# A change to a kernel

A Trainium2 kernel in raw Bass. Each change is traced through the code before it is run; then its result is given, and at the end why.

## The inputs

From the reference program:

~~~python
kernel_name = 'mk_gnn_resnorm_d2_gnn_r16_3ba587'
~~~

The reference program's inputs, by name, type and shape:

~~~text
x: float32 [625, 512]
src: int32 [20625]
dst: int32 [20625]
edge_type_2: int32 [20625]
L0_gnn_W: float32 [512, 512]
L0_gnn_b: float32 [512]
L0_gnn_gamma: float32 [512]
L0_gnn_beta: float32 [512]
L1_gnn_basis1: float32 [30, 512, 512]
L1_gnn_att1: float32 [2, 30]
L1_gnn_gate_w1: float32 [2, 512, 1]
L1_gnn_root1: float32 [512, 512]
L1_gnn_bias1: float32 [512]
L1_gnn_basis2: float32 [30, 512, 512]
L1_gnn_att2: float32 [2, 30]
L1_gnn_gate_w2: float32 [2, 512, 1]
L1_gnn_root2: float32 [512, 512]
L1_gnn_bias2: float32 [512]
~~~

## The kernel

This version passes the check below. Parts that the changes do not touch are left out, as marked.

~~~python
from contextlib import ExitStack
import numpy as np
import concourse.bass as bass
from concourse import mybir
F32 = mybir.dt.float32
F32R = mybir.dt.float32r
F16 = mybir.dt.float16
BF16 = mybir.dt.bfloat16
U16 = mybir.dt.uint16
I32 = mybir.dt.int32
ALU = mybir.AluOpType
ACT = mybir.ActivationFunctionType
AX = mybir.AxisListType
P = 128
N = 625
D = 512
E = 20625
NB = 30
R = 2
PC = 125
NC = N // PC
KC = D // P
N2 = N + 1
HALF = ((0, 320), (320, N2 - 320))
T = -(-E // P)
G = 6
NG = T // G
W = 32
WIN = R * W
BW = N - 1 + W
ROWS = T // 2
MAXW = -(-N // W)
assert T == NG * G and T == 2 * ROWS and G % 2 == 0
KB = 4
PB = NB * KB
CH = 8
SUB = 4
RING = 4
OH = 6
WBLK = 6
EPS = 1e-5
def gnn_block(nc, x, src, dst, etype, W0, b0, gamma, beta,
              basis1, att1, gate1, root1, bias1, basis2, att2, gate2, root2, bias2, out):
    ctx = ExitStack()
    def sem(name):
        return ctx.enter_context(nc.semaphore(name))
    def sb(name, shape, dt, scope=ctx):
        return scope.enter_context(nc.sbuf_tensor(name, shape, dt))
    def share(*phases):
        def length(tensors):
            return sum(int(np.prod(shape[1:])) * (2 if dt in (F16, BF16, U16) else 4) for _, shape, dt in tensors)
# ... lines 52 to 63 left out
    with ctx:
        reg_r = share([("basis_ring", [P, RING, SUB, D], F32)], [("res", [PC, NC, D], F32)])
        ring, res = reg_r["basis_ring"], reg_r["res"]
# ... lines 67 to 74 left out
        w0_raw, xw, rows_i, BB = (reg_b[n] for n in ("w0_raw", "xw", "rows_i", "BB"))
# ... lines 76 to 87 left out
        xT_full, xT_lo, xT_hi, z, AT, dinv_b, diag, root1_raw, x_sum, root1_lo, root1_hi, zg = (
            reg_z[n] for n in ("xT_full", "xT_lo", "xT_hi", "z", "AT", "dinv_b", "diag", "root1_raw", "x_sum", "root1_lo", "root1_hi", "zg"))
# ... lines 90 to 93 left out
        w0T_full, w0T_lo, w0T_hi, hf, r1T, root2_raw, root2_lo, root2_hi = (
            reg_q[n] for n in ("w0T_full", "w0T_lo", "w0T_hi", "hf", "r1T", "root2_raw", "root2_lo", "root2_hi"))
# ... lines 96 to 100 left out
        ident = sb("ident", [P, P], F32)
        ident16 = sb("ident16", [P, P], BF16)
        iota_f = sb("iota_f", [P, 640], F16)
        ones_r = sb("ones_r", [PC, P], F32R)
        ones_f = sb("ones_f", [P, P], F32)
# ... lines 106 to 111 left out
        attp = sb("attp", [PB, 2, R], F32)
        mask4 = sb("mask4", [PB, KB], F32)
        S = sb("S", [PB, 2, SUB, 32], F32)
        gw = sb("gw", [P, 2, KC, R], F32)
        gw_hl = sb("gw_hl", [P, 2, KC, 2, R], F32R)
        pair_sum = sb("pair_sum", [2 * R, R], F32)
# ... lines 118 to 129 left out
        psM = ctx.enter_context(nc.psum_tensor("psM", [P, 4, 512], F32))
        psE = ctx.enter_context(nc.psum_tensor("psE", [P, 2, 512], F32))
        psW = ctx.enter_context(nc.psum_tensor("psW", [P, 2, 512], F32))
        rows_set = sem("rows_set")
        edges_in, att_in = sem("edges_in"), sem("att_in")
        x_in, w0_in, small_in = sem("x_in"), sem("w0_in"), sem("small_in")
        root1_in, root2_in, bias2_in = sem("root1_in"), sem("root2_in"), sem("bias2_in")
        basis_in = [sem(f"basis_in{i}") for i in range(RING)]
        basis_used = sem("basis_used")
        w_hi, w_lo = sem("w_hi"), sem("w_lo")
        w_moved = [sem(f"w_moved{i}") for i in range(2)]
        consts = sem("consts")
# ... lines 142 to 144 left out
        ident_in = sem("ident_in")
# ... lines 146 to 156 left out
        in_lo, in_hi = sem("in_lo"), sem("in_hi")
# ... lines 158 to 175 left out
        def use(name, by):
            uses[name] = len(releaser)
            releaser.append(by)
# ... lines 179 to 194 left out
        NBB = -(-NC * R * NC // 4)
# ... lines 196 to 204 left out
        for L in range(2):
# ... lines 206 to 218 left out
        def bank(name):
            return psM[:, uses[name] % 4, :]
        def wait_full(eng, name):
            eng.wait_ge(main_full, uses[name] + 1)
        def release(ins, name, by):
            assert releaser[uses[name]] == by
            ins.then_inc(free_act if by == "act" else free_dve, 1)
        def wait_free(pe, name):
            before = uses[name] - 4
            if before >= 0:
                by = releaser[before]
                pe.wait_ge(free_act if by == "act" else free_dve, releaser[:before + 1].count(by))
        def natural(ap):
            return ap.rearrange("p (k c u) -> p c u k", k=KB, c=KC)
        def in_q(ap):
            return ap.rearrange("p (c u k) -> p c u k", k=KB, c=KC)
        def q_as_natural(ap):
            return ap.rearrange("p (c u k) -> p k c u", k=KB, c=KC)
        def w_block(L, kc):
            b = L * KC + kc
            return w03[:, b % WBLK] if b % WBLK < 4 else w45[:, b % WBLK - 4]
        FIRST_LATE = 2 * (WBLK - KC) + CH
        def edge_rows(eng, a, v):
            whole = E // (2 * P)
            eng.dma_start(rows_i[0:whole, a], v[0:whole * 2 * P].rearrange("(t h e) -> t h e", h=2, e=P)) \
                .then_inc(edges_in, 16)
            eng.dma_start(rows_i[whole:ROWS, a].rearrange("t h e -> t (h e)")[:, 0:E - whole * 2 * P],
                          v[whole * 2 * P:E].rearrange("(t e) -> t e", t=1)).then_inc(edges_in, 16)
        block = ctx.enter_context(nc.Block())
        @block.sync
        def _(sp):
            sp.wait_ge(rows_set, 3)
            edge_rows(sp, 1, dst)
            for L, a in enumerate((att1, att2)):
                for r in range(R):
                    sp.dma_start(attp[:, L, r], a[r].unsqueeze(1).broadcast_to([NB, KB]),
                                 allow_slow_non_contiguous=True).then_inc(att_in, 16)
            def load(n):
                L, c, g = n // (CH * SUB), n // SUB % CH, n % SUB
                if n >= RING:
                    sp.wait_ge(basis_used, n - RING + 1)
                rows = (basis1, basis2)[L].rearrange("b (k c j g) o -> (b k) c g j o", k=KB, c=CH, j=4, g=SUB)
                sp.dma_start(ring[0:PB, n % RING], rows[:, c, g]).then_inc(basis_in[n % RING], 16)
            def move(cc):
                L, c = cc // CH, cc % CH
                sp.wait_ge(w_lo, cc + 1)
                if L * KC + c // 2 >= WBLK:
                    sp.wait_ge(main_full, uses[("Z", 0, NC - 1, R - 1)] + 1)
                elif L * KC + c // 2 >= 4:
                    sp.wait_ge(adj_used, T)
                for r in range(R):
                    for j in range(4):
                        sp.dma_start(w_block(L, c // 2)[64 * (c % 2) + 16 * j:64 * (c % 2) + 16 * j + 16, r]
                                     .bitcast(F32),
                                     stage[32 * j + 16 * r:32 * j + 16 * r + 16, cc % 2].bitcast(F32)
                                     ).then_inc(w_moved[cc % 2], 16)
            for n in range(2 * CH * SUB):
                load(n)
                if n >= SUB and n % SUB == SUB - 1 and n // SUB <= FIRST_LATE:
                    move(n // SUB - 1)
            for cc in range(FIRST_LATE, 2 * CH):
                move(cc)
            for c in range(NC):
                sp.wait_ge(o_ready, c + 1)
                sp.dma_start(out.rearrange("(c p) o -> p c o", p=PC)[:, c], xs[:, c]).then_inc(out_done, 16)
            sp.wait_ge(out_done, 16 * NC)
        @block.gpsimd
        def _(pool):
            chained = [0]
            def link(ins):
                chained[0] += 1
                ins.then_inc(pchain, 1)
                pool.wait_ge(pchain, chained[0])
# ... lines 292 to 296 left out
            nc.gpsimd.affine_select(out=ident[:], in_=ident[:], compare_op=ALU.not_equal, fill=1.0, base=0,
                                    pattern=[[-1, P]], channel_multiplier=1).then_inc(consts, 1)
            nc.gpsimd.iota(iota_f[:], pattern=[[1, 640]], base=0, channel_multiplier=0,
                           allow_small_or_imprecise_dtypes=True).then_inc(consts, 1)
            nc.gpsimd.memset(mhalf[:], -0.5).then_inc(consts, 1)
            nc.gpsimd.memset(ones_f[:], 1.0).then_inc(consts, 1)
            nc.gpsimd.memset(BB[:, NC * R * N:].bitcast(F32), 0.0).then_inc(consts, 1)
            nc.gpsimd.memset(B[:], 0).then_inc(consts, 1)
            def diff(g):
                n = min(G, T - g * G)
                if g >= 2:
                    pool.wait_ge(win_ready, g - 1)
                nc.gpsimd.tensor_tensor(
                    oh_diff[:, g % 2, 0:n * WIN].rearrange("p (t w) -> p t w", t=n),
                    iota_f[:, 0:WIN].unsqueeze(1).broadcast_to([P, n, WIN]),
                    key[:, g * G:g * G + n].unsqueeze(2).broadcast_to([P, n, WIN]),
                    ALU.subtract).then_inc(diff_ready, 1)
            pool.wait_ge(consts, 6)
            pool.wait_ge(key_ready, 1)
            diff(0)
# ... lines 317 to 328 left out
            def small(dst_ap, src_ap):
                pool.dma_start(dst_ap, src_ap, allow_slow_non_contiguous=True).then_inc(small_in, 16)
# ... lines 331 to 338 left out
            def inverse_root(t, width, by=rstd_ready):
                nc.gpsimd.tensor_tensor(t, t, mhalf[0:t.shape[0], 0:width], ALU.pow).then_inc(by, 1)
# ... lines 341 to 361 left out
        def _(pe):
            last = [None]
            def mm3(o, l_hi, l_lo, r_hi, r_lo, start, stop):
                nc.tensor.matmul(o, l_hi, r_hi, start=start, stop=False)
                nc.tensor.matmul(o, l_hi, r_lo, start=False, stop=False)
                last[0] = nc.tensor.matmul(o, l_lo, r_hi, start=False, stop=stop)
            def done():
                last[0].then_inc(main_full, 1)
            def basis(cc):
                L = cc // CH
                if cc == 0:
                    pe.wait_ge(ident_in, 2)
                if cc >= 2:
                    pe.wait_ge(w_lo, cc - 1)
                for g in range(SUB):
                    n = cc * SUB + g
                    pe.wait_ge(basis_in[n % RING], 16 * (n // RING + 1))
                    for j in range(4):
                        m = nc.tensor.matmul(psW[32 * j:32 * j + 32, cc % 2, :], S[:, L, g, :],
                                             ring[0:PB, n % RING, j, :], start=(g == 0), stop=(g == SUB - 1))
                    m.then_inc(basis_used, 1)
            pe.wait_ge(consts, 4)
            pe.wait_ge(rows_ready, 1)
            for a in range(3):
                wait_free(pe, ("edge", a))
                for h in range(2):
                    last[0] = nc.tensor.transpose(bank(("edge", a))[:, h * ROWS:(h + 1) * ROWS], rows_f[:, a, h, :],
# ... lines 389 to 407 left out
            for k in range(KC):
                wait_free(pe, ("w0T", k))
                for o in range(KC):
                    last[0] = nc.tensor.transpose(bank(("w0T", k))[:, o * P:(o + 1) * P],
                                                  w0_raw[:, o, k * P:(k + 1) * P], ident[:])
                done()
            def xw_chunk(c):
                pe.wait_ge(in_lo, NC + KC)
                wait_free(pe, ("xw", c))
                for k in range(KC):
                    n = slice(c * PC, (c + 1) * PC)
                    mm3(bank(("xw", c))[0:PC, :], xT_hi[:, k, n], xT_lo[:, k, n], w0T_hi[:, k], w0T_lo[:, k],
                        k == 0, k == KC - 1)
                done()
            for g in range(NG):
                pe.wait_ge(win_ready, g + 1)
                if g >= 2:
                    pe.wait_ge(win_added, g - 1)
                n = min(G, T - g * G)
                for j in range(n):
# ... lines 428 to 430 left out
                        m = nc.tensor.matmul(psE[0:PC, g % 2, c * WIN:(c + 1) * WIN],
                                             oh_src[:, t % OH, c * PC:(c + 1) * PC],
                                             oh_win[:, g % 2, j * WIN:(j + 1) * WIN],
                                             start=(j == 0 and c == 0), stop=(j == n - 1 and c == NC - 1),
                                             skip_group_check=True)
                    m.then_inc(adj_used, 1)
                if g >= 12 and (g - 12) < NC:
                    xw_chunk(g - 12)
                if g % 4 == 3:
                    basis(g // 4)
            more = nc.values_load(more_i[0:1, 0:1], engines=[mybir.EngineType.PE], min_val=0, max_val=N // W)
            with pe.If(more > 0):
                with pe.Fori(0, more) as r:
                    with pe.Fori(0, T) as t:
                        pe.wait_ge(gen_ready, r * T + t + 1)
                        for c in range(NC):
                            m = nc.tensor.matmul(psE[0:PC, 0, c * WIN:(c + 1) * WIN], oh_src[:, 0, c * PC:(c + 1) * PC],
                                                 oh_win[:, 0, 0:WIN], start=(c == 0), stop=(c == NC - 1),
                                                 skip_group_check=True)
                        m.then_inc(gen_used, 1)
            basis(6)
            pe.wait_ge(at_ready, 1)
            wait_free(pe, "deg")
            for c in range(NC):
                for s in range(NC):
                    last[0] = nc.tensor.matmul(bank("deg")[0:PC, 2 * c:2 * c + 2], AT[:, s, c * PC:(c + 1) * PC],
                                               ones_r[:, 0:2], start=(s == 0), stop=(s == NC - 1))
            done()
            basis(7)
            pe.wait_ge(diag_ready, 1)
            for h, (c0, c1) in enumerate(((0, 4), (4, NC))):
                wait_free(pe, ("dinv", h))
                for c in range(c0, c1):
                    last[0] = nc.tensor.matmul(bank(("dinv", h))[:, (c - c0) * PC:(c - c0 + 1) * PC], ones_f[0:PC, :],
                                               diag[:, c, :], start=True, stop=True)
# ... lines 466 to 494 left out
                pe.wait_ge(x1_ready, c + 1)
                wait_free(pe, ("x1T", c))
                for k in range(KC):
                    last[0] = nc.tensor.transpose(bank(("x1T", c))[:, k * PC:(k + 1) * PC],
                                                  xs[:, c, k * P:(k + 1) * P], ident[0:PC, 0:PC])
                done()
            basis(10)
            pe.wait_ge(root_ready, KC)
            for f in range(KC):
                for h, (a, n) in enumerate(HALF):
                    wait_free(pe, ("root1", f, h))
                    if (f, h) == (0, 0):
                        pe.wait_ge(t_ready, NC)
                    for k in range(KC):
                        mm3(bank(("root1", f, h))[:, 0:n], root1_hi[:, k, f * P:(f + 1) * P], root1_lo[:, k, f * P:(f + 1) * P],
                            hlT[:, 0, k, a:a + n], hlT[:, 1, k, a:a + n], k == 0, k == KC - 1)
                    done()
            for cc in range(11, 14):
                basis(cc)
            def gates_and_z(L):
                if L == 1:
                    pe.wait_ge(t_ready, NC + 2 * KC)
                else:
                    pe.wait_ge(gw_ready, 1)
                for h, (a, n) in enumerate(HALF):
                    wait_free(pe, ("gate_rows", L, h))
                    for k in range(KC):
                        for i in range(2):
                            last[0] = nc.tensor.matmul(bank(("gate_rows", L, h))[0:2 * R, 0:n],
                                                       gw_hl[:, L, k].rearrange("p i r -> p (i r)"),
                                                       hlT[:, i, k, a:a + n], start=(k + i == 0),
                                                       stop=(k == KC - 1 and i == 1))
                    done()
                for b in range(2):
                    pe.wait_ge(w_moved[b], 128 * (CH // 2) * (L + 1))
                for c in range(NC):
                    n = slice(c * PC, (c + 1) * PC)
                    for r in range(R):
                        wait_free(pe, ("Z", L, c, r))
                        for k in range(KC):
                            w = w_block(L, k)
                            mm3(bank(("Z", L, c, r))[0:PC, :], hlT[:, 0, k, n], hlT[:, 1, k, n], w[:, r, 0], w[:, r, 1],
                                k == 0, k == KC - 1)
                        done()
                        if (c, r) == (0, 0):
                            pe.wait_ge(gate_rows_ready, 2 * (L + 1))
                            wait_free(pe, ("gate", L))
                            for d in range(NC):
                                last[0] = nc.tensor.matmul(bank(("gate", L))[0:PC, R * d:R * d + R],
                                                           gate_rows[:, d * PC:(d + 1) * PC], pair_sum[:],
                                                           start=True, stop=True)
                            done()
            gates_and_z(0)
            basis(14)
            for f in range(KC):
                for h, (a, n) in enumerate(HALF):
                    wait_free(pe, ("h", f, h))
                    for d in range(NC):
                        if f == 0 and h == 0:
                            pe.wait_ge(zg_ready, R * (d + 1))
                        for r in range(R):
                            at = (d * R + r) * N + a
                            for i in range(2):
                                last[0] = nc.tensor.matmul(bank(("h", f, h))[:, 0:n], zg[:, i, d, r, f * P:(f + 1) * P],
                                                           BB[:, at:at + n], start=(d + r + i == 0),
                                                           stop=(d == NC - 1 and r + i == 2))
                    done()
            basis(15)
            gates_and_z(1)
            for c in range(NC):
                wait_free(pe, ("out", c))
                if c == 0:
                    pe.wait_ge(root_ready, KC + 1)
                n = slice(c * PC, (c + 1) * PC)
# ... lines 569 to 581 left out
        def _(act):
# ... lines 583 to 588 left out
            def link(ins):
                chained[0] += 1
                ins.then_inc(achain, 1)
                act.wait_ge(achain, chained[0])
            def w_part(cc):
                act.wait_ge(basis_used, SUB * (cc + 1))
                if cc >= 2:
                    act.wait_ge(w_moved[cc % 2], 128 * (cc // 2))
                hi, full = stage[:, cc % 2, 0, :], psW[:, cc % 2, :]
                if cc < CH:
                    hi, full = in_q(hi), natural(full)
                nc.scalar.activation(hi, full, ACT.Copy).then_inc(w_hi, 1)
            def window(g):
                n = min(G, T - g * G) * WIN
                act.wait_ge(diff_ready, g + 1)
                link(nc.scalar.activation(oh_diff[:, g % 2, 0:n], oh_diff[:, g % 2, 0:n], ACT.Abs))
                if g >= 2:
                    act.wait_ge(adj_used, G * (g - 1))
                nc.scalar.activation(oh_win[:, g % 2, 0:n], oh_diff[:, g % 2, 0:n], ACT.Relu,
                                     bias=ones_f[:, 0:1], scale=-1.0).then_inc(win_ready, 1)
            def parts(full, hi, ps, name):
                wait_full(act, name)
                nc.scalar.activation(hi, ps, ACT.Copy).then_inc(achain, 1)
                chained[0] += 1
                ins = nc.scalar.activation(full, ps, ACT.Copy)
                ins.then_inc(achain, 1)
                chained[0] += 1
                act.wait_ge(achain, chained[0])
                act.sem_inc(free_act, 1)
                act.sem_inc(in_hi, 1)
            act.wait_ge(consts, 4)
            for c in range(NC):
                n = slice(c * PC, (c + 1) * PC)
# ... lines 622 to 624 left out
            window(1)
            for k in range(KC):
                parts(w0T_full[:, k, :], w0T_hi[:, k, :], bank(("w0T", k)), ("w0T", k))
            for g in range(NG):
                if g >= 2:
                    window(g)
                if g >= 14 and g - 14 < NC:
                    c = g - 14
                    wait_full(act, ("xw", c))
                    release(nc.scalar.activation(xw[:, c, :], bank(("xw", c))[0:PC, :], ACT.Copy), ("xw", c), "act")
                if g % 4 == 1 and g >= 5:
                    w_part(g // 4 - 1)
            w_part(6)
            act.wait_ge(free_act, releaser[:uses[("xw", NC - 1)] + 1].count("act"))
            act.wait_ge(dinv_ready, 1)
            for c in range(NC):
                nc.scalar.activation(z[:, 0, c, :], xw[:, c, :], ACT.Copy, scale=dinv_p[:, c:c + 1]).then_inc(z_hi, 1)
            w_part(7)
            act.wait_ge(z_ready, NC)
            for b in range(NBB):
                n = min(4, NC * R * NC - 4 * b)
                wait_full(act, ("bb", b))
                release(nc.scalar.activation(BB[:, 4 * b * PC:(4 * b + n) * PC].rearrange("p (b n) -> p b n", b=n),
                                             bank(("bb", b)).bitcast(U16)[0:PC, 0:n * P]
# ... lines 649 to 655 left out
            for k in range(KC):
                nc.scalar.activation(in_q(root1_hi[:, k]), natural(root1_raw[:, k]), ACT.Copy).then_inc(root_hi, 1)
            w_part(9)
            for c in range(NC):
                wait_full(act, ("x1T", c))
                nc.scalar.activation(hlT[:, 0, :, c * PC:(c + 1) * PC],
                                     bank(("x1T", c))[:, 0:KC * PC].rearrange("p (k n) -> p k n", k=KC),
                                     ACT.Copy).then_inc(t_hi, 1)
            w_part(10)
            act.wait_ge(small_in, small_total)
            for f in range(KC):
                for h, (a, n) in enumerate(HALF):
                    wait_full(act, ("root1", f, h))
                    n = min(n, N - a)
                    release(nc.scalar.activation(r1T[:, f, a:a + n], bank(("root1", f, h))[:, 0:n], ACT.Identity,
                                                 bias=bias1_q[:, f:f + 1]), ("root1", f, h), "act")
            for cc in range(11, 14):
                w_part(cc)
            def gates_and_z(L):
                for h, (a, n) in enumerate(HALF):
                    wait_full(act, ("gate_rows", L, h))
                    ins = nc.scalar.activation(gate_rows[:, a:a + n], bank(("gate_rows", L, h))[0:2 * R, 0:n], ACT.Copy)
                    link(ins)
                    act.sem_inc(free_act, 1)
                    act.sem_inc(gate_rows_ready, 1)
                wait_full(act, ("gate", L))
                ins = nc.scalar.activation(gate[:, L].rearrange("p c r -> p (c r)"), bank(("gate", L))[0:PC, 0:R * NC],
                                           ACT.Sigmoid)
                link(ins)
                act.sem_inc(free_act, 1)
                act.sem_inc(gate_ready, 1)
                for c in range(NC):
                    for r in range(R):
                        wait_full(act, ("Z", L, c, r))
                        nc.scalar.activation(zg[:, 0, c, r, :], bank(("Z", L, c, r))[0:PC, :], ACT.Copy,
                                             scale=gate[:, L, c, r:r + 1]).then_inc(zg_hi, 1)
            gates_and_z(0)
            w_part(14)
            for f in range(KC):
                for h, (a, n) in enumerate(HALF):
                    n = min(n, N - a)
                    act.wait_ge(h_sum, 2 * f + h + 1)
                    nc.scalar.activation(hlT[:, 0, f, a:a + n], r1T[:, f, a:a + n], ACT.Relu).then_inc(t_hi, 1)
            w_part(15)
            act.wait_ge(root2_in, 16 * KC)
            nc.scalar.activation(root2_hi[:], root2_raw[:], ACT.Copy).then_inc(root_hi, 1)
            gates_and_z(1)
        @block.vector
        def _(dve):
            chained = [0]
            def link(ins):
                chained[0] += 1
                ins.then_inc(vchain, 1)
                dve.wait_ge(vchain, chained[0])
            v = nc.vector
            dve.wait_ge(edges_in, 16 * 6)
            link(v.tensor_copy(rows_f[:], rows_i[:]))
            dve.sem_inc(rows_ready, 1)
            for i, op in enumerate((ALU.min, ALU.max)):
                last = v.tensor_reduce(mm[:, i:i + 1], rows_f[:, 1].rearrange("t h e -> t (h e)"), AX.X, op)
            last.then_inc(minmax_ready, 1)
            dve.wait_ge(consts, 6)
            for a in range(3):
                wait_full(dve, ("edge", a))
# ... lines 720 to 740 left out
                                 edgeT[:, 1, :].rearrange("p (g t) -> p g t", t=G),
                                 base_b[:].unsqueeze(2).broadcast_to([P, NG, G]), ALU.subtract))
            link(v.tensor_scalar(key[:], key2[:], float(W), 1000.0, ALU.is_ge, ALU.mult))
            link(v.tensor_tensor(key[:], key[:], key2[:], ALU.add))
            link(v.tensor_tensor(key[:], key[:], edgeT[:, 2, :], ALU.add))
            dve.sem_inc(key_ready, 1)
            def setup():
                v.tensor_copy(ident16[:], ident[:]).then_inc(ident_in, 1)
                v.tensor_copy(ones_r[:], ones_f[0:PC, :])
                link(v.tensor_reduce(mask4[:], ident[0:PB, 0:PB].rearrange("p (b k) -> p k b", k=KB), AX.X, ALU.add))
                dve.wait_ge(att_in, 16 * 2 * R)
                link(v.memset(S[:], 0.0))
                for L in range(2):
                    for g in range(SUB):
                        for r in range(R):
                            last = v.tensor_scalar(S[:, L, g, 16 * r + 4 * g:16 * r + 4 * g + 4], mask4[:],
                                                   attp[:, L, r:r + 1], None, ALU.mult)
                last.then_inc(ident_in, 1)
                v.tensor_reduce(pair_sum[:], ident[0:2 * R, 0:2 * R].rearrange("p (i r) -> p r i", r=R), AX.X, ALU.add)
            def w_part(cc):
                dve.wait_ge(w_hi, cc + 1)
                lo, full, hi = stage[:, cc % 2, 1, :], psW[:, cc % 2, :], stage[:, cc % 2, 0, :].bitcast(F32)
                if cc < CH:
                    lo, full, hi = in_q(lo), natural(full), in_q(hi)
                v.tensor_tensor(lo, full, hi, ALU.subtract).then_inc(w_lo, 1)
            def add_window(g):
                at = nc.values_load(base_i[0:1, g:g + 1], engines=[mybir.EngineType.DVE], min_val=0, max_val=N - 1)
                dve.wait_ge(adj_used, min(T, G * (g + 1)))
                to = B[:, :, :, bass.ds(at, W)]
                link(v.tensor_tensor(to, to, psE[0:PC, g % 2, 0:NC * WIN].rearrange("p (c t w) -> p c t w", c=NC, t=R),
                                     ALU.add))
                dve.sem_inc(win_added, 1)
            for t in range(T):
                if t >= OH:
                    dve.wait_ge(adj_used, t - OH + 1)
                v.tensor_scalar(oh_src[:, t % OH, 0:N2], iota_f[:, 0:N2], edgeT[:, 0, t:t + 1], None, ALU.is_equal) \
                    .then_inc(src_ready, 1)
                if t == 2 * G - 1:
                    setup()
                if t % G == G // 2 and t > G:
                    add_window(t // G - 1)
                if t % (4 * G) == 2 * G - 2 and t > 4 * G:
                    w_part(t // (4 * G) - 1)
            add_window(NG - 2) if (T - 1) % G < G // 2 else None
            add_window(NG - 1)
            more = nc.values_load(more_i[0:1, 0:1], engines=[mybir.EngineType.DVE], min_val=0, max_val=N // W)
            with dve.If(more > 0):
                ROUND = 8
                v.tensor_copy(tile_f[:].rearrange("p (g t) -> p g t", t=G),
                              gmm[0:1, 0, :].unsqueeze(2).broadcast_to([1, NG, G])).then_inc(round_step, 1)
                dve.wait_ge(round_step, 1)
                with dve.Fori(0, more) as r:
# ... lines 793 to 805 left out
                    with dve.Fori(0, T) as t:
# ... lines 807 to 814 left out
                        v.tensor_tensor(to, to, psE[0:PC, 0, 0:NC * WIN]
                                        .rearrange("p (c t w) -> p c t w", c=NC, t=R), ALU.add).then_inc(gen_added, 1)
                        dve.wait_ge(gen_added, r * T + t + 1)
            v.tensor_tensor(AT[:], B[:, :, 0, 0:N2], B[:, :, 1, 0:N2], ALU.add).then_inc(vchain, 1)
            chained[0] += 1
            dve.wait_ge(vchain, chained[0])
            for c in range(NC):
                d = AT[:, c, c * PC:(c + 1) * PC]
                last = v.tensor_tensor(d, d.bitcast(F32), ident[0:PC, 0:PC], ALU.add)
            last.then_inc(at_ready, 1)
            w_part(6)
            wait_full(dve, "deg")
            link(v.tensor_copy(deg[:], bank("deg")[0:PC, 0:2 * NC:2]))
            dve.sem_inc(free_dve, 1)
            dve.sem_inc(deg_ready, 1)
            dve.wait_ge(dinv_ready, 1)
            for c in range(NC):
                last = v.tensor_scalar(diag[:, c, :], ident[0:PC, 0:PC], dinv_p[:, c:c + 1], None, ALU.mult)
# ... lines 833 to 836 left out
                        ("dinv", h), "dve")
            for c in range(NC):
                dve.wait_ge(z_hi, c + 1)
                v.scalar_tensor_tensor(out=z[:, 1, c, :], in0=xw[:, c, :], scalar=dinv_p[:, c:c + 1],
                                       in1=z[:, 0, c, :].bitcast(F32), op0=ALU.mult, op1=ALU.subtract) \
                    .then_inc(z_ready, 1)
            w_part(7)
            for f in range(KC):
                for h, (a, n) in enumerate(HALF):
                    n = min(n, N - a)
                    wait_full(dve, ("agg0", f, h))
                    link(v.tensor_tensor(hf[:, f, a:a + n], bank(("agg0", f, h))[:, 0:n], dinv_b[:, a:a + n], ALU.mult))
                    dve.sem_inc(free_dve, 1)
# ... lines 850 to 864 left out
            def statistics(c, full):
                link(v.bn_stats(lst[:, c, :], full))
                link(v.bn_aggr(lag[:, c, :], lst[:, c, :]))
                v.tensor_scalar(lrs[:, c:c + 1], lag[:, c, 1:2], EPS, None, ALU.add).then_inc(var_ready, 1)
            def normalise(L, c, full, ready):
                dve.wait_ge(rstd_ready, 2 + L * NC + c)
                v.tensor_scalar(xs[:, c, :], full, lag[:, c, 0:1], lrs[:, c:c + 1], ALU.subtract, ALU.mult) \
                    .then_inc(ready, 1)
# ... lines 873 to 891 left out
                n = slice(c * PC, (c + 1) * PC)
                ins = v.tensor_tensor(hlT[:, 1, :, n], bank(("x1T", c))[:, 0:KC * PC].rearrange("p (k n) -> p k n", k=KC),
                                      hlT[:, 0, :, n].bitcast(F32), ALU.subtract)
                link(ins)
                dve.sem_inc(free_dve, 1)
                dve.sem_inc(t_ready, 1)
            w_part(10)
            link(v.tensor_copy(gw_hl[:, :, :, 0], gw[:]))
            v.tensor_tensor(gw_hl[:, :, :, 1], gw[:], gw_hl[:, :, :, 0].bitcast(F32), ALU.subtract).then_inc(gw_ready, 1)
            for cc in range(11, 14):
                w_part(cc)
            def z_parts(L):
                dve.wait_ge(gate_ready, L + 1)
                for c in range(NC):
                    for r in range(R):
                        u = (L * NC + c) * R + r
                        dve.wait_ge(zg_hi, u + 1)
                        link(v.scalar_tensor_tensor(out=zg[:, 1, c, r, :], in0=bank(("Z", L, c, r))[0:PC, :],
                                                    scalar=gate[:, L, c, r:r + 1], in1=zg[:, 0, c, r, :].bitcast(F32),
                                                    op0=ALU.mult, op1=ALU.subtract))
                        dve.sem_inc(free_dve, 1)
                        dve.sem_inc(zg_ready, 1)
            z_parts(0)
            w_part(14)
            for f in range(KC):
                for h, (a, n) in enumerate(HALF):
                    n = min(n, N - a)
                    wait_full(dve, ("h", f, h))
                    t = r1T[:, f, a:a + n]
                    link(v.tensor_tensor(t, t, bank(("h", f, h))[:, 0:n], ALU.add))
                    dve.sem_inc(free_dve, 1)
                    dve.sem_inc(h_sum, 1)
                    dve.wait_ge(t_hi, NC + 2 * f + h + 1)
                    v.scalar_tensor_tensor(out=hlT[:, 1, f, a:a + n], in0=t, scalar=0.0,
                                           in1=hlT[:, 0, f, a:a + n].bitcast(F32), op0=ALU.max, op1=ALU.subtract) \
                        .then_inc(t_ready, 1)
            w_part(15)
            dve.wait_ge(root_hi, KC + 1)
            v.tensor_tensor(root2_lo[:], root2_raw[:], root2_hi[:].bitcast(F32), ALU.subtract).then_inc(root_ready, 1)
            z_parts(1)
            dve.wait_ge(bias2_in, 16)
            dve.wait_ge(basis_used, 2 * CH * SUB)
            for c in range(NC):
                t = res[:, c, :].rearrange("p (k c u) -> p k c u", k=KB, c=KC)
# ... lines 936 to 945 left out
_INS = ["x", "src", "dst", "edge_type_2", "L0_gnn_W", "L0_gnn_b", "L0_gnn_gamma", "L0_gnn_beta",
        "L1_gnn_basis1", "L1_gnn_att1", "L1_gnn_gate_w1", "L1_gnn_root1", "L1_gnn_bias1",
        "L1_gnn_basis2", "L1_gnn_att2", "L1_gnn_gate_w2", "L1_gnn_root2", "L1_gnn_bias2"]
def kernel(**inputs):
# ... lines 950 to 953 left out
    for name in _INS:
        a = np.ascontiguousarray(inputs[name])
        arrays[f"in_{name}_dram"] = a
        args.append(nc.dram_tensor(f"in_{name}_dram", a.shape, mybir.dt.from_np(a.dtype), kind="ExternalInput").ap())
    out = nc.dram_tensor("out_0_dram", (N, D), F32, kind="ExternalOutput").ap()
# ... lines 959 to 962 left out
~~~

## The check

Each version is built for the chip and then run in the instruction-level simulator with its race detector on. The run must end, and the outputs must be finite and agree with the reference within bounds. A version can fail by a data race, a semaphore race, a deadlock, NaN or inf, wrong values, a read of memory that it has not written, or a refusal by the build. The simulator fills memory that was never written with NaN and refuses most reads of bytes that still belong to an earlier tile.

## Change 1, to the kernel above

~~~diff
--- before.py
+++ after.py
@@ -36,7 +36,7 @@
 CH = 8
 SUB = 4
 RING = 4
-OH = 6
+OH = 10
 WBLK = 6
 EPS = 1e-5
 def gnn_block(nc, x, src, dst, etype, W0, b0, gamma, beta,
@@ -237,6 +237,8 @@
         def w_block(L, kc):
             b = L * KC + kc
             return w03[:, b % WBLK] if b % WBLK < 4 else w45[:, b % WBLK - 4]
+        FIRST_XW = NG - NC * KC
+        LEAD = 2
         FIRST_LATE = 2 * (WBLK - KC) + CH
         def edge_rows(eng, a, v):
             whole = E // (2 * P)
@@ -274,10 +276,13 @@
                                      ).then_inc(w_moved[cc % 2], 16)
             for n in range(2 * CH * SUB):
                 load(n)
-                if n >= SUB and n % SUB == SUB - 1 and n // SUB <= FIRST_LATE:
-                    move(n // SUB - 1)
-            for cc in range(FIRST_LATE, 2 * CH):
-                move(cc)
+                if n % SUB == SUB - 1:
+                    if 0 < n // SUB <= FIRST_LATE:
+                        move(n // SUB - 1)
+                    elif n // SUB > FIRST_LATE + 1:
+                        move(n // SUB - 2)
+            move(2 * CH - 2)
+            move(2 * CH - 1)
             for c in range(NC):
                 sp.wait_ge(o_ready, c + 1)
                 sp.dma_start(out.rearrange("(c p) o -> p c o", p=PC)[:, c], xs[:, c]).then_inc(out_done, 16)
@@ -367,19 +372,20 @@
                 last[0] = nc.tensor.matmul(o, l_lo, r_hi, start=False, stop=stop)
             def done():
                 last[0].then_inc(main_full, 1)
+            def basis_part(n):
+                cc, g = n // SUB, n % SUB
+                if n == 0:
+                    pe.wait_ge(ident_in, 2)
+                if g == 0 and cc >= 2:
+                    pe.wait_ge(w_lo, cc - 1)
+                pe.wait_ge(basis_in[n % RING], 16 * (n // RING + 1))
+                for j in range(4):
+                    m = nc.tensor.matmul(psW[32 * j:32 * j + 32, cc % 2, :], S[:, cc // CH, g, :],
+                                         ring[0:PB, n % RING, j, :], start=(g == 0), stop=(g == SUB - 1))
+                m.then_inc(basis_used, 1)
             def basis(cc):
-                L = cc // CH
-                if cc == 0:
-                    pe.wait_ge(ident_in, 2)
-                if cc >= 2:
-                    pe.wait_ge(w_lo, cc - 1)
-                for g in range(SUB):
-                    n = cc * SUB + g
-                    pe.wait_ge(basis_in[n % RING], 16 * (n // RING + 1))
-                    for j in range(4):
-                        m = nc.tensor.matmul(psW[32 * j:32 * j + 32, cc % 2, :], S[:, L, g, :],
-                                             ring[0:PB, n % RING, j, :], start=(g == 0), stop=(g == SUB - 1))
-                    m.then_inc(basis_used, 1)
+                for n in range(cc * SUB, (cc + 1) * SUB):
+                    basis_part(n)
             pe.wait_ge(consts, 4)
             pe.wait_ge(rows_ready, 1)
             for a in range(3):
@@ -411,14 +417,17 @@
                     last[0] = nc.tensor.transpose(bank(("w0T", k))[:, o * P:(o + 1) * P],
                                                   w0_raw[:, o, k * P:(k + 1) * P], ident[:])
                 done()
-            def xw_chunk(c):
-                pe.wait_ge(in_lo, NC + KC)
-                wait_free(pe, ("xw", c))
-                for k in range(KC):
-                    n = slice(c * PC, (c + 1) * PC)
-                    mm3(bank(("xw", c))[0:PC, :], xT_hi[:, k, n], xT_lo[:, k, n], w0T_hi[:, k], w0T_lo[:, k],
-                        k == 0, k == KC - 1)
-                done()
+            def xw_part(i):
+                c, k = i // KC, i % KC
+                n = slice(c * PC, (c + 1) * PC)
+                if k == 0:
+                    pe.wait_ge(in_lo, NC + KC)
+                    wait_free(pe, ("xw", c))
+                mm3(bank(("xw", c))[0:PC, :], xT_hi[:, k, n], xT_lo[:, k, n], w0T_hi[:, k], w0T_lo[:, k],
+                    k == 0, k == KC - 1)
+                if k == KC - 1:
+                    done()
+            basis(0)
             for g in range(NG):
                 pe.wait_ge(win_ready, g + 1)
                 if g >= 2:
@@ -434,10 +443,12 @@
                                              start=(j == 0 and c == 0), stop=(j == n - 1 and c == NC - 1),
                                              skip_group_check=True)
                     m.then_inc(adj_used, 1)
-                if g >= 12 and (g - 12) < NC:
-                    xw_chunk(g - 12)
-                if g % 4 == 3:
-                    basis(g // 4)
+                if g >= FIRST_XW:
+                    xw_part(g - FIRST_XW)
+                if g >= LEAD:
+                    basis_part(SUB + g - LEAD)
+            for n in range(SUB + NG - LEAD, 2 * CH * SUB // 2):
+                basis_part(n)
             more = nc.values_load(more_i[0:1, 0:1], engines=[mybir.EngineType.PE], min_val=0, max_val=N // W)
             with pe.If(more > 0):
                 with pe.Fori(0, more) as r:
@@ -448,7 +459,6 @@
                                                  oh_win[:, 0, 0:WIN], start=(c == 0), stop=(c == NC - 1),
                                                  skip_group_check=True)
                         m.then_inc(gen_used, 1)
-            basis(6)
             pe.wait_ge(at_ready, 1)
             wait_free(pe, "deg")
             for c in range(NC):
@@ -456,7 +466,6 @@
                     last[0] = nc.tensor.matmul(bank("deg")[0:PC, 2 * c:2 * c + 2], AT[:, s, c * PC:(c + 1) * PC],
                                                ones_r[:, 0:2], start=(s == 0), stop=(s == NC - 1))
             done()
-            basis(7)
             pe.wait_ge(diag_ready, 1)
             for h, (c0, c1) in enumerate(((0, 4), (4, NC))):
                 wait_free(pe, ("dinv", h))
@@ -498,7 +507,6 @@
                     last[0] = nc.tensor.transpose(bank(("x1T", c))[:, k * PC:(k + 1) * PC],
                                                   xs[:, c, k * P:(k + 1) * P], ident[0:PC, 0:PC])
                 done()
-            basis(10)
             pe.wait_ge(root_ready, KC)
             for f in range(KC):
                 for h, (a, n) in enumerate(HALF):
@@ -509,8 +517,7 @@
                         mm3(bank(("root1", f, h))[:, 0:n], root1_hi[:, k, f * P:(f + 1) * P], root1_lo[:, k, f * P:(f + 1) * P],
                             hlT[:, 0, k, a:a + n], hlT[:, 1, k, a:a + n], k == 0, k == KC - 1)
                     done()
-            for cc in range(11, 14):
-                basis(cc)
+            basis(10)
             def gates_and_z(L):
                 if L == 1:
                     pe.wait_ge(t_ready, NC + 2 * KC)
@@ -544,8 +551,10 @@
                                                            gate_rows[:, d * PC:(d + 1) * PC], pair_sum[:],
                                                            start=True, stop=True)
                             done()
+                    if L == 0 and c == 2:
+                        basis(11)
             gates_and_z(0)
-            basis(14)
+            basis(12)
             for f in range(KC):
                 for h, (a, n) in enumerate(HALF):
                     wait_free(pe, ("h", f, h))
@@ -559,7 +568,8 @@
                                                            BB[:, at:at + n], start=(d + r + i == 0),
                                                            stop=(d == NC - 1 and r + i == 2))
                     done()
-            basis(15)
+                if f < 3:
+                    basis(13 + f)
             gates_and_z(1)
             for c in range(NC):
                 wait_free(pe, ("out", c))
@@ -628,18 +638,21 @@
             for g in range(NG):
                 if g >= 2:
                     window(g)
-                if g >= 14 and g - 14 < NC:
-                    c = g - 14
+                if g - FIRST_XW > KC and (g - FIRST_XW) % KC == 1:
+                    c = (g - FIRST_XW) // KC - 1
                     wait_full(act, ("xw", c))
                     release(nc.scalar.activation(xw[:, c, :], bank(("xw", c))[0:PC, :], ACT.Copy), ("xw", c), "act")
-                if g % 4 == 1 and g >= 5:
-                    w_part(g // 4 - 1)
+                if g % 4 == 3:
+                    w_part(g // 4)
+            for c in range(NC - 1, NC):
+                wait_full(act, ("xw", c))
+                release(nc.scalar.activation(xw[:, c, :], bank(("xw", c))[0:PC, :], ACT.Copy), ("xw", c), "act")
             w_part(6)
+            w_part(7)
             act.wait_ge(free_act, releaser[:uses[("xw", NC - 1)] + 1].count("act"))
             act.wait_ge(dinv_ready, 1)
             for c in range(NC):
                 nc.scalar.activation(z[:, 0, c, :], xw[:, c, :], ACT.Copy, scale=dinv_p[:, c:c + 1]).then_inc(z_hi, 1)
-            w_part(7)
             act.wait_ge(z_ready, NC)
             for b in range(NBB):
                 n = min(4, NC * R * NC - 4 * b)
@@ -661,7 +674,6 @@
                 nc.scalar.activation(hlT[:, 0, :, c * PC:(c + 1) * PC],
                                      bank(("x1T", c))[:, 0:KC * PC].rearrange("p (k n) -> p k n", k=KC),
                                      ACT.Copy).then_inc(t_hi, 1)
-            w_part(10)
             act.wait_ge(small_in, small_total)
             for f in range(KC):
                 for h, (a, n) in enumerate(HALF):
@@ -669,8 +681,7 @@
                     n = min(n, N - a)
                     release(nc.scalar.activation(r1T[:, f, a:a + n], bank(("root1", f, h))[:, 0:n], ACT.Identity,
                                                  bias=bias1_q[:, f:f + 1]), ("root1", f, h), "act")
-            for cc in range(11, 14):
-                w_part(cc)
+            w_part(10)
             def gates_and_z(L):
                 for h, (a, n) in enumerate(HALF):
                     wait_full(act, ("gate_rows", L, h))
@@ -689,14 +700,17 @@
                         wait_full(act, ("Z", L, c, r))
                         nc.scalar.activation(zg[:, 0, c, r, :], bank(("Z", L, c, r))[0:PC, :], ACT.Copy,
                                              scale=gate[:, L, c, r:r + 1]).then_inc(zg_hi, 1)
+                    if L == 0 and c == 3:
+                        w_part(11)
             gates_and_z(0)
-            w_part(14)
+            w_part(12)
             for f in range(KC):
                 for h, (a, n) in enumerate(HALF):
                     n = min(n, N - a)
                     act.wait_ge(h_sum, 2 * f + h + 1)
                     nc.scalar.activation(hlT[:, 0, f, a:a + n], r1T[:, f, a:a + n], ACT.Relu).then_inc(t_hi, 1)
-            w_part(15)
+                if f < 3:
+                    w_part(13 + f)
             act.wait_ge(root2_in, 16 * KC)
             nc.scalar.activation(root2_hi[:], root2_raw[:], ACT.Copy).then_inc(root_hi, 1)
             gates_and_z(1)
@@ -708,6 +722,19 @@
                 ins.then_inc(vchain, 1)
                 dve.wait_ge(vchain, chained[0])
             v = nc.vector
+            dve.wait_ge(consts, 4)
+            v.tensor_copy(ident16[:], ident[:]).then_inc(ident_in, 1)
+            v.tensor_copy(ones_r[:], ones_f[0:PC, :])
+            link(v.tensor_reduce(mask4[:], ident[0:PB, 0:PB].rearrange("p (b k) -> p k b", k=KB), AX.X, ALU.add))
+            dve.wait_ge(att_in, 16 * 2 * R)
+            link(v.memset(S[:], 0.0))
+            for L in range(2):
+                for g in range(SUB):
+                    for r in range(R):
+                        last = v.tensor_scalar(S[:, L, g, 16 * r + 4 * g:16 * r + 4 * g + 4], mask4[:],
+                                               attp[:, L, r:r + 1], None, ALU.mult)
+            last.then_inc(ident_in, 1)
+            v.tensor_reduce(pair_sum[:], ident[0:2 * R, 0:2 * R].rearrange("p (i r) -> p r i", r=R), AX.X, ALU.add)
             dve.wait_ge(edges_in, 16 * 6)
             link(v.tensor_copy(rows_f[:], rows_i[:]))
             dve.sem_inc(rows_ready, 1)
@@ -744,19 +771,6 @@
             link(v.tensor_tensor(key[:], key[:], key2[:], ALU.add))
             link(v.tensor_tensor(key[:], key[:], edgeT[:, 2, :], ALU.add))
             dve.sem_inc(key_ready, 1)
-            def setup():
-                v.tensor_copy(ident16[:], ident[:]).then_inc(ident_in, 1)
-                v.tensor_copy(ones_r[:], ones_f[0:PC, :])
-                link(v.tensor_reduce(mask4[:], ident[0:PB, 0:PB].rearrange("p (b k) -> p k b", k=KB), AX.X, ALU.add))
-                dve.wait_ge(att_in, 16 * 2 * R)
-                link(v.memset(S[:], 0.0))
-                for L in range(2):
-                    for g in range(SUB):
-                        for r in range(R):
-                            last = v.tensor_scalar(S[:, L, g, 16 * r + 4 * g:16 * r + 4 * g + 4], mask4[:],
-                                                   attp[:, L, r:r + 1], None, ALU.mult)
-                last.then_inc(ident_in, 1)
-                v.tensor_reduce(pair_sum[:], ident[0:2 * R, 0:2 * R].rearrange("p (i r) -> p r i", r=R), AX.X, ALU.add)
             def w_part(cc):
                 dve.wait_ge(w_hi, cc + 1)
                 lo, full, hi = stage[:, cc % 2, 1, :], psW[:, cc % 2, :], stage[:, cc % 2, 0, :].bitcast(F32)
@@ -775,12 +789,10 @@
                     dve.wait_ge(adj_used, t - OH + 1)
                 v.tensor_scalar(oh_src[:, t % OH, 0:N2], iota_f[:, 0:N2], edgeT[:, 0, t:t + 1], None, ALU.is_equal) \
                     .then_inc(src_ready, 1)
-                if t == 2 * G - 1:
-                    setup()
                 if t % G == G // 2 and t > G:
                     add_window(t // G - 1)
-                if t % (4 * G) == 2 * G - 2 and t > 4 * G:
-                    w_part(t // (4 * G) - 1)
+                if t % (4 * G) == 3 * G + 2:
+                    w_part(t // (4 * G))
             add_window(NG - 2) if (T - 1) % G < G // 2 else None
             add_window(NG - 1)
             more = nc.values_load(more_i[0:1, 0:1], engines=[mybir.EngineType.DVE], min_val=0, max_val=N // W)
@@ -823,6 +835,7 @@
                 last = v.tensor_tensor(d, d.bitcast(F32), ident[0:PC, 0:PC], ALU.add)
             last.then_inc(at_ready, 1)
             w_part(6)
+            w_part(7)
             wait_full(dve, "deg")
             link(v.tensor_copy(deg[:], bank("deg")[0:PC, 0:2 * NC:2]))
             dve.sem_inc(free_dve, 1)
@@ -840,7 +853,6 @@
                 v.scalar_tensor_tensor(out=z[:, 1, c, :], in0=xw[:, c, :], scalar=dinv_p[:, c:c + 1],
                                        in1=z[:, 0, c, :].bitcast(F32), op0=ALU.mult, op1=ALU.subtract) \
                     .then_inc(z_ready, 1)
-            w_part(7)
             for f in range(KC):
                 for h, (a, n) in enumerate(HALF):
                     n = min(n, N - a)
@@ -895,11 +907,9 @@
                 link(ins)
                 dve.sem_inc(free_dve, 1)
                 dve.sem_inc(t_ready, 1)
-            w_part(10)
             link(v.tensor_copy(gw_hl[:, :, :, 0], gw[:]))
             v.tensor_tensor(gw_hl[:, :, :, 1], gw[:], gw_hl[:, :, :, 0].bitcast(F32), ALU.subtract).then_inc(gw_ready, 1)
-            for cc in range(11, 14):
-                w_part(cc)
+            w_part(10)
             def z_parts(L):
                 dve.wait_ge(gate_ready, L + 1)
                 for c in range(NC):
@@ -911,8 +921,10 @@
                                                     op0=ALU.mult, op1=ALU.subtract))
                         dve.sem_inc(free_dve, 1)
                         dve.sem_inc(zg_ready, 1)
+                    if L == 0 and c == 3:
+                        w_part(11)
             z_parts(0)
-            w_part(14)
+            w_part(12)
             for f in range(KC):
                 for h, (a, n) in enumerate(HALF):
                     n = min(n, N - a)
@@ -925,7 +937,8 @@
                     v.scalar_tensor_tensor(out=hlT[:, 1, f, a:a + n], in0=t, scalar=0.0,
                                            in1=hlT[:, 0, f, a:a + n].bitcast(F32), op0=ALU.max, op1=ALU.subtract) \
                         .then_inc(t_ready, 1)
-            w_part(15)
+                if f < 3:
+                    w_part(13 + f)
             dve.wait_ge(root_hi, KC + 1)
             v.tensor_tensor(root2_lo[:], root2_raw[:], root2_hi[:].bitcast(F32), ALU.subtract).then_inc(root_ready, 1)
             z_parts(1)
~~~

### Trace

1. Hunks, in order.
 - `OH = 10`: `oh_src` slots 6→10.
 - `FIRST_XW = NG - NC * KC` and `LEAD = 2`.
 - SP: order of `move` for cc 12..15 against the loads (`ring`, `stage`, `w_block`, `w_moved`).
 - PE: `basis` split into `basis_part`; `xw_chunk` into `xw_part`; `basis(0)` before the window loop; basis 6, 7 before the fallback; 10..15 spread.
 - ACT and DVE: `w_part` and xw copies moved to match.
 - DVE: `setup` moved to the block's start.

2. Constants. T = 162, NG = 27, so `FIRST_XW` = 27 - 20 = 7. `xw_part(g - 7)` runs i = 0..19 for g = 7..26, exactly NC*KC parts. Basis parts: `basis(0)` gives n = 0..3, g = 2..26 gives n = 4..28, the tail `range(29, 32)` gives 29..31. Parts 0..31 appear once each, in order.

3. `OH`. DVE writes slot t % 10 after `dve.wait_ge(adj_used, t - OH + 1)`: t = 10 waits for 1, t = 161 for 152, which releases the tenant t - 10. PE also uses `t % OH`. Four more slots of about 640 narrow values would be near 5 KiB; the declaration and the total are left out, so no space verdict can be formed. `move` of blocks 4 and 5 still waits for `adj_used, T`, and its `w_lo` for cc = 8 comes after the fallback in DVE order, so a shared region stays protected there.

4. Early setup. Does DVE read anything unwritten? `dve.wait_ge(consts, 4)` covers the increments of `affine_select` (ident), iota, mhalf and ones_f in Pool order; PE and ACT use that same threshold for the same data. `mask4` is linked before use, `S` memset is linked before the `tensor_scalar` writes, and `att_in` is awaited at 64 = four DMAs × 16. SP issues these after `rows_set` and its dst rows, neither of which waits on the printed DVE work. The loss of `setup` at t = 11 removes no wait that another line needs: `consts, 6` is still waited on later.

5. Does `basis(0)` before the window loop hang? It needs `ident_in` 2 (step 4) and loads 0..3, which have no `basis_used` wait. Closed.

6. Main loop, cc = 0. ACT reaches `w_part(0)` at g = 3, needing `basis_used` 4, supplied before the loop. DVE reaches it at t = 20. PE part n = 8 at g = 6 waits for `w_lo` 1. DVE at t = 20 needs `adj_used` 11 and `add_window(1)` at t = 15 needs 12, both available from g = 0, 1. SP runs `move(0)` after load 7, then load 8. No cycle.

7. Middle, cc = 2. PE part 11 runs at g = 9. ACT `w_part(2)` comes after `window(11)`, which needs `adj_used` 60, end of g = 9. It needs `basis_used` 12 and `w_moved[0]` 128 from `move(0)`. DVE reaches `w_part(2)` at t = 68 after `add_window(9)` at t = 63, which needs 60. PE at g = 9 needs `win_added` 8, not the window that DVE adds at t = 63. Closed.

8. Last, cc = 5. DVE t = 140, ACT g = 23: `window(23)` needs 132, end of g = 21; part 23 runs at g = 21. PE g = 26 wants part 28 with `w_lo` 6 and load 28, which follows `move(5)`, also waiting for `w_lo` 6. DVE at t = 140 has added windows 0..21 and needs only `adj_used` 131 for its slot. No cycle. `w_part(6)` and `w_part(7)` follow the loop on both engines; PE has parts 24..31 before the fallback and the at_ready wait. Part 28's `w_lo` 6 does not need them.

9. xw copies. ACT copies c = 0..3 at g = 12, 16, 20, 24; PE finishes c at g = 10 + 4c, so each is ready without a later window. c = 4 finishes at g = 26 and is copied after the loop. `wait_free` for xw 4 at g = 23 needs xw 0, copied at ACT g = 12. No other psM group falls between parts, so spreading the accumulation clears no bits: the Trainium skill's PSUM page confines a start flag's clearing to its bank and quadrants, and adjacency uses psE, basis psW.

10. `in_lo` is now required at g = 7, not 12. Could Pool be blocked before producing the nine low parts? While PE stands there, `adj_used` is 48, so windows through 9 can run and `diff` can reach g = 11. ACT's inputs come before `window(2)`. The Pool lines that produce the low parts are left out; whether they all precede a later `diff` is not shown. No failure follows from printed lines.

11. psW reuse. `if g == 0 and cc >= 2: pe.wait_ge(w_lo, cc - 1)` protects bank cc % 2, since DVE's `w_lo` follows ACT's `w_hi`. `stage` is protected by `w_moved[cc % 2]` at 128*(cc//2): eight DMAs × 16 per move. Moves cc and cc + 2 cannot overlap, because ACT waits for the first in full. This answers the warning on the skill's DMA page about two transfers sharing one semaphore between chunks.

12. Late SP order. n//SUB = 12 gives `move(11)`, 13 none, 14 `move(12)`, 15 `move(13)`, then 14 and 15. Each once. `move(12)` waits for the last Z of layer 0 before overwriting block 0, then load 60 follows. Load 60 is needed only by `basis(15)`, after h with f = 2, when Z is long done. Closed by program order.

13. Late basis. `basis(11)` after Z c = 2 needs `w_lo` 10 and load 44, behind `move(9)`; both precede. ACT and DVE do `w_part(11)` after c = 3, and PE needs nothing from it until `basis(13)`; load 52 follows `move(11)`, also `w_lo` 12. `basis(12)` needs `w_lo` 11 from `w_part(10)`, before `z_parts(0)`.

14. h loop. `basis(14)` needs `w_lo` 13, from before the loop. `basis(15)` needs 14, from f = 0. ACT `w_part(14)` needs `move(12)`, which needs load 59 and `basis_used` 56, from `basis(13)`. `w_part(15)` needs `move(13)`, after load 63 and `basis_used` 60. All are earlier PE work. Layer 1's `w_moved` 1024 is met by all sixteen moves.

15. Weighing. No fault is found. The riskiest new access is SP's `move(12)` into layer 0's block before the last loads, closed by the `main_full` wait on `("Z", 0, NC - 1, R - 1)`. Remaining risks are the hidden space total and hidden Pool order for `in_lo`; the forecast is a pass.

Verdict before the run: it passes the check (chance of passing: 82 in 100).

### Result

The version passed the check.

## Why change 1 passed

A near version deadlocked:

~~~text
DeadlockException: Deadlock detected!
simulate(): machine quiescent with 11 timeline(s) still parked — deadlock:
  Core 0: ACT waits for an instruction of its own.
  The program has branches, so an instruction said to be still to come may never run.
  Core 0: ACT is stuck at I-3305 (EventSemaphore, just before kernel.py:654): free_act (Sem126) is 13 and must be >= 14. ACT I-3313 (Activation, kernel.py:659) would add 1, but comes 7 instructions after this wait, on the same engine; 26 more instructions would add to it.
[cut]
~~~

From that version to this one:

~~~diff
--- before.py
+++ after.py
@@ -238,4 +238,5 @@
             b = L * KC + kc
             return w03[:, b % WBLK] if b % WBLK < 4 else w45[:, b % WBLK - 4]
+        FIRST_XW = NG - NC * KC
         LEAD = 2
         FIRST_LATE = 2 * (WBLK - KC) + CH
@@ -443,6 +444,6 @@
                                              skip_group_check=True)
                     m.then_inc(adj_used, 1)
-                if g >= NG - NC * KC:
-                    xw_part(g - (NG - NC * KC))
+                if g >= FIRST_XW:
+                    xw_part(g - FIRST_XW)
                 if g >= LEAD:
                     basis_part(SUB + g - LEAD)
@@ -638,6 +639,6 @@
                 if g >= 2:
                     window(g)
-                c = (g - (NG - NC * KC) - KC - 1) // KC
-                if c >= 0 and g % KC == NG % KC:
+                if g - FIRST_XW > KC and (g - FIRST_XW) % KC == 1:
+                    c = (g - FIRST_XW) // KC - 1
                     wait_full(act, ("xw", c))
                     release(nc.scalar.activation(xw[:, c, :], bank(("xw", c))[0:PC, :], ACT.Copy), ("xw", c), "act")
~~~

The easiest place to break was the ACT schedule for the `xw` copies. PE now finishes chunk c at g = 10 + 4c, and ACT must copy and release each of the five chunks once.

The passing line `if g - FIRST_XW > KC and (g - FIRST_XW) % KC == 1`, with `FIRST_XW` = 7, fires at g = 12, 16, 20, 24. Then `c = (g - FIRST_XW) // KC - 1` gives 0, 1, 2, 3. The loop after the windows takes c = 4.

The near version tested `c >= 0 and g % KC == NG % KC`, that is g ≥ 12 and g % 4 = 3. It fires at g = 15, 19, 23 with c = 0, 1, 2; g = 27 lies outside the loop. Chunk 3 is never copied, so one `free_act` increment is missing.

That fits the message exactly. `act.wait_ge(free_act, releaser[:uses[("xw", NC - 1)] + 1].count("act"))` stops at 13 where 14 is needed. The next increment comes later on ACT itself, so nothing can supply it.

The rule comes from code and message: a counted wait on an engine's own releases needs every release it counts to be issued before it. Both versions share the PE schedule, since `FIRST_XW` only names `NG - NC * KC`.

The trace in hindsight. Step 9 decided it: copies at g = 12, 16, 20, 24 for c = 0..3, then c = 4 after the loop, against PE finishing at g = 10 + 4c; the recount agrees. It did not name the `free_act` count before the z loop, which is the wait that depends on those five releases.

Step 3 left the space total open and step 10 left the Pool order behind `in_lo` open, both resting on left-out lines. The pass settles both for the build and the simulated run; it proves nothing about chip timing. Steps 11 to 14 recount correctly: `w_moved` 128 per move, `basis_used` 56 and 60, and `w_moved` 1024 at the end.

To carry over. When a consumer's copies are rescheduled by a modulo test inside a loop, list every trip that fires and the index it gives, and check that each index appears once before the wait that counts all the releases.
